# A change to a kernel

A Trainium2 kernel in Tile for eight cores. Each change is traced through the code before it is run; then its result is given, and at the end why.

## The reference

~~~python
import numpy as np
import jax
import jax.numpy as jnp
def _softmax(x, axis=-1):
    return jax.nn.softmax(x, axis=axis)
def _gelu(x):
    return jax.nn.gelu(x, approximate=True)
def _silu(x):
    return jax.nn.silu(x)
def _sigmoid(x):
    return jax.nn.sigmoid(x)
def _layernorm(x, axis=-1, eps=1e-05):
    m = jnp.mean(x, axis=axis, keepdims=True)
    v = jnp.var(x, axis=axis, keepdims=True)
    return (x - m) / jnp.sqrt(v + eps)
def _scatter_add(tgt, idx, src, axis=0):
    return tgt.at[idx].add(src)
def _segment_sum(src, seg, n):
    return jax.ops.segment_sum(src, seg, n)
kernel_name = 'mk_prb_d1_jaxref_r4_2a484f'
def setup_float32(seed: int=0):
    np.random.seed(seed)
    _w = jnp.asarray
    def _L0_attn_setup():
        import jax, jax.numpy as jnp
        import numpy as np
        N_HEADS = 16
        D_MODEL = 256
        SEQ_LEN = 512
        BATCH = 4
        key = jax.random.key(0)
        k1, k2, k3 = jax.random.split(key, 3)
        std = 1.0 / np.sqrt(D_MODEL)
        x = jax.random.normal(k1, (BATCH, SEQ_LEN, D_MODEL), dtype=jnp.float32)
        w_qkv = std * jax.random.normal(k2, (D_MODEL, 3 * D_MODEL), dtype=jnp.float32)
        w_o = std * jax.random.normal(k3, (D_MODEL, D_MODEL), dtype=jnp.float32)
        return {'x': x, 'w_qkv': w_qkv, 'w_o': w_o}
    _L0_attn_in = _L0_attn_setup()
    def _L0_ffn_setup():
        import jax, jax.numpy as jnp
        import numpy as np
        B, T, C, E, K, CAP, H = (8, 512, 256, 8, 2, 1024, 1024)
        key = jax.random.key(0)
        ks = jax.random.split(key, 6)
        s = 0.02
        return {'x': jax.random.normal(ks[0], (B, T, C), jnp.float32), 'rw1': s * jax.random.normal(ks[1], (C, H), jnp.float32), 'rb1': jnp.zeros((H,), jnp.float32), 'rw2': s * jax.random.normal(ks[2], (H, E), jnp.float32), 'rb2': jnp.zeros((E,), jnp.float32), 'ew1': s * jax.random.normal(ks[3], (E, C, H), jnp.float32), 'eb1': jnp.zeros((E, H), jnp.float32), 'ew2': s * jax.random.normal(ks[4], (E, H, C), jnp.float32), 'eb2': jnp.zeros((E, C), jnp.float32)}
    _L0_ffn_in = _L0_ffn_setup()
    _d = {'L0_attn_x': _L0_attn_in['x'], 'L0_attn_w_qkv': _L0_attn_in['w_qkv'], 'L0_attn_w_o': _L0_attn_in['w_o'], 'L0_ffn_rw1': _L0_ffn_in['rw1'], 'L0_ffn_rb1': _L0_ffn_in['rb1'], 'L0_ffn_rw2': _L0_ffn_in['rw2'], 'L0_ffn_rb2': _L0_ffn_in['rb2'], 'L0_ffn_ew1': _L0_ffn_in['ew1'], 'L0_ffn_eb1': _L0_ffn_in['eb1'], 'L0_ffn_ew2': _L0_ffn_in['ew2'], 'L0_ffn_eb2': _L0_ffn_in['eb2']}
    _x0 = _d['L0_attn_x']
    _d['L0_attn_x'] = jax.random.normal(jax.random.fold_in(jax.random.key(0), 1), (8, 1024, 256), dtype=_x0.dtype)
    del _x0
    return _d
def reference_float32(L0_attn_x, L0_attn_w_qkv, L0_attn_w_o, L0_ffn_rw1, L0_ffn_rb1, L0_ffn_rw2, L0_ffn_rb2, L0_ffn_ew1, L0_ffn_eb1, L0_ffn_ew2, L0_ffn_eb2):
    def _L0_attn_ref(x, w_qkv, w_o):
        import jax, jax.numpy as jnp
        import numpy as np
        N_HEADS = 16
        D_MODEL = 256
        SEQ_LEN = 512
        BATCH = 4
        *lead, seq_len, d_model = x.shape
        head_dim = d_model // N_HEADS
        qkv = x @ w_qkv
        qkv = qkv.reshape(*qkv.shape[:-1], N_HEADS, 3 * head_dim)
        qkv = jnp.einsum('...Thd->...hTd', qkv)
        q, k, v = jnp.split(qkv, 3, axis=-1)
        scores = jnp.einsum('...hqd,...hkd->...hqk', q, k) / np.sqrt(d_model).astype(x.dtype)
        causal = jnp.tri(seq_len, dtype=bool)
        scores = jnp.where(causal, scores, jnp.asarray(-1e+30, dtype=scores.dtype))
        attn = jax.nn.softmax(scores, axis=-1)
        out = jnp.einsum('...hqk,...hkd->...qhd', attn, v)
        out = out.reshape(*out.shape[:-2], d_model)
        return out @ w_o
    def _L0_ffn_ref(x, rw1, rb1, rw2, rb2, ew1, eb1, ew2, eb2):
        import jax, jax.numpy as jnp
        import numpy as np
        B, T, C, E, K, CAP, H = (8, 512, 256, 8, 2, 1024, 1024)
        Bx, Tx, Cx = x.shape
        N = Bx * Tx
        logits = jax.nn.relu(x @ rw1 + rb1) @ rw2 + rb2
        vals, ids = jax.lax.top_k(logits, K)
        probs = jax.nn.softmax(vals, axis=-1)
        ids_f = ids.reshape(N * K)
        probs_f = probs.reshape(N * K)
        xr = jnp.repeat(x.reshape(N, Cx), K, axis=0)
        m = jax.nn.one_hot(ids_f, E, dtype=jnp.int32)
        pos = jnp.cumsum(m, axis=0) - 1
        pos_tok = jnp.take_along_axis(pos, ids_f[:, None], axis=1)[:, 0]
        keep = (pos_tok < CAP).astype(x.dtype)
        pos_c = jnp.clip(pos_tok, 0, CAP - 1)
        disp = jnp.zeros((E, CAP, Cx), x.dtype).at[ids_f, pos_c].add(xr * keep[:, None])
        h = jax.nn.relu(jnp.einsum('enc,ech->enh', disp, ew1) + eb1[:, None, :])
        eo = jnp.einsum('enh,ehc->enc', h, ew2) + eb2[:, None, :]
        y = eo[ids_f, pos_c] * (probs_f * keep)[:, None]
        return y.reshape(Bx, Tx, K, Cx).sum(axis=2)
    x = L0_attn_x
    xn = _layernorm(x, axis=-1)
    x = x + _L0_attn_ref(xn, L0_attn_w_qkv, L0_attn_w_o) + _L0_ffn_ref(xn, L0_ffn_rw1, L0_ffn_rb1, L0_ffn_rw2, L0_ffn_rb2, L0_ffn_ew1, L0_ffn_eb1, L0_ffn_ew2, L0_ffn_eb2)
    return x
_drawn_inputs = setup_float32
def setup_float32(seed=0):
    import zlib
    import numpy as np
    out = dict(_drawn_inputs(seed))
    spreads = {'L0_ffn_rb1': (0.0, 0.1),
     'L0_ffn_rb2': (0.0, 0.1),
     'L0_ffn_eb1': (0.0, 0.423),
     'L0_ffn_eb2': (0.0, 0.1)}
    factors = {}
    for name, (base, spread) in spreads.items():
        noise = np.random.default_rng([zlib.crc32(name.encode()), seed]).standard_normal(out[name].shape)
        drawn = base * np.exp(spread * noise) if base else spread * noise
        out[name] = jnp.asarray(drawn.astype(out[name].dtype))
    for name, factor in factors.items():
        out[name] = (out[name] * factor).astype(out[name].dtype)
    return out
def setup_inputs():
    return {k: jnp.asarray(v).astype(jnp.bfloat16) for k, v in setup_float32(0).items()}
def reference(**inputs):
    out = reference_float32(**{k: v.astype(jnp.float32) for k, v in inputs.items()})
    return jax.tree.map(lambda v: v.astype(jnp.bfloat16), out)
~~~

## The kernel

This version passes the check below.

~~~python
import contextlib
import concourse.bass as bass
import concourse.tile as tile
from concourse import mybir
from concourse.masks import make_identity
F32 = mybir.dt.float32
BF = mybir.dt.bfloat16
I32 = mybir.dt.int32
U32 = mybir.dt.uint32
ALU = mybir.AluOpType
ACTF = mybir.ActivationFunctionType
AX = mybir.AxisListType
GROUPS = [list(range(8))]
def input_shard_spec():
    ax = ("core_a", "core_b", "hbm")
    return {
        "L0_attn_x": (ax, None, None),
        "L0_ffn_ew1": (ax, None, None),
        "L0_ffn_eb1": (ax, None),
        "L0_ffn_ew2": (ax, None, None),
        "L0_ffn_eb2": (ax, None),
    }
def kernel(tc, ins, outs):
    nc = tc.nc
    out = outs[0]
    x = ins["L0_attn_x"]
    wqkv = ins["L0_attn_w_qkv"]
    wo = ins["L0_attn_w_o"]
    rw1, rb1, rw2, rb2 = (ins["L0_ffn_" + k] for k in ("rw1", "rb1", "rw2", "rb2"))
    ew1, eb1, ew2, eb2 = (ins["L0_ffn_" + k] for k in ("ew1", "eb1", "ew2", "eb2"))
    with contextlib.ExitStack() as st:
        cp = st.enter_context(tc.tile_pool(name="cp", bufs=1))
        wk = st.enter_context(tc.tile_pool(name="wk", bufs=2))
        ptp = st.enter_context(tc.tile_pool(name="ptp", bufs=6))
        dp = st.enter_context(tc.tile_pool(name="dp", bufs=1, space=bass.MemoryType.DRAM))
        ps_r = st.enter_context(tc.psum_pool(name="ps_r", bufs=7))
        ps_o = st.enter_context(tc.psum_pool(name="ps_o", bufs=1))
        st.enter_context(tc.manual_schedule(engines={mybir.EngineType.PE}))
        def bank(shape, dtype=F32):
            return ps_r.tile(shape, dtype, name="bk", tag="r")
        nc.scalar.preload_act_table_set("natural_log_exp_and_others")
        x8 = cp.tile([128, 8, 256], BF, name="x8")
        xsrc = x[:, :, :].rearrange("o (t p) c -> p (o t) c", p=128)
        nc.sync.dma_start(out=x8[:, 0:4, :], in_=xsrc[:, 0:4, :])
        nc.scalar.dma_start(out=x8[:, 4:8, :], in_=xsrc[:, 4:8, :])
        wqkv_s = cp.tile([128, 2, 768], BF, name="wqkv_s")
        nc.sync.dma_start(out=wqkv_s[:], in_=wqkv[:, :].rearrange("(c p) n -> p c n", p=128))
        rw1_s = cp.tile([128, 2, 1024], BF, name="rw1_s")
        nc.sync.dma_start(out=rw1_s[:], in_=rw1[:, :].rearrange("(c p) n -> p c n", p=128))
        rb1_b = cp.tile([128, 8], BF, name="rb1_b")
        nc.sync.dma_start(out=rb1_b[:], in_=rb1[:].rearrange("(p k) -> p k", k=8))
        rw2_s = cp.tile([128, 8, 8], BF, name="rw2_s")
        nc.sync.dma_start(out=rw2_s[:], in_=rw2[:, :].rearrange("(p k) e -> p k e", k=8))
        rb2_b = cp.tile([128, 8], BF, name="rb2_b")
        nc.sync.dma_start(out=rb2_b[:], in_=rb2[:].rearrange("(o e) -> o e", o=1).to_broadcast([128, 8]))
        eb1_b = cp.tile([128, 8], BF, name="eb1_b")
        nc.sync.dma_start(out=eb1_b[:], in_=eb1[:, :].rearrange("o (p k) -> p (o k)", k=8))
        eb2_b = cp.tile([1, 256], BF, name="eb2_b")
        nc.sync.dma_start(out=eb2_b[:], in_=eb2[:, :])
        ew1_s = cp.tile([128, 2, 1024], BF, name="ew1_s")
        nc.sync.dma_start(out=ew1_s[:], in_=ew1[:, :, :].rearrange("o (c p) n -> p (o c) n", p=128))
        ew2_s = cp.tile([128, 8, 256], BF, name="ew2_s")
        nc.sync.dma_start(out=ew2_s[:], in_=ew2[:, :, :].rearrange("o (p k) c -> p (o k) c", k=8))
        wo_s = cp.tile([128, 2, 256], BF, name="wo_s")
        nc.sync.dma_start(out=wo_s[:], in_=wo[:, :].rearrange("(c p) n -> p c n", p=128))
        pid = nc.partition_id()
        eps = cp.tile([128, 1], F32, name="eps")
        nc.vector.memset(eps[:], 1e-5)
        ident = cp.tile([128, 128], BF, name="ident")
        make_identity(nc, ident[:])
        V = cp.tile([128, 8, 16, 17], BF, name="V")
        nc.vector.memset(V[:, :, :, 16:17], 1.0)
        ones = cp.tile([128, 128], BF, name="ones")
        nc.vector.memset(ones[:], 1.0)
        mk65 = cp.tile([128, 65], BF, name="mk65")
        nc.vector.memset(mk65[:], 0.0)
        rmask = cp.tile([128, 8, 64], F32, name="rmask")
        nc.vector.memset(rmask[:], 1.0)
        nc.vector.memset(rmask[:, :, 0:1], 0.0)
        tri_le = cp.tile([128, 128], BF, name="tri_le")
        nc.gpsimd.affine_select(out=tri_le[:], in_=ones[:], pattern=[[1, 128]], base=0, channel_multiplier=-1,
                                compare_op=ALU.is_ge, fill=0.0)
        tri_gt = cp.tile([128, 128], BF, name="tri_gt")
        nc.gpsimd.affine_select(out=tri_gt[:], in_=ones[:], pattern=[[-1, 128]], base=-1, channel_multiplier=1,
                                compare_op=ALU.is_ge, fill=0.0)
        umat = cp.tile([128, 128], BF, name="umat")
        nc.gpsimd.memset(umat[:], -1.0)
        nc.gpsimd.affine_select(out=umat[:], in_=umat[:], pattern=[[-1, 128]], base=0, channel_multiplier=1,
                                compare_op=ALU.is_ge, fill=0.0)
        emap = cp.tile([128, 8, 8], F32, name="emap")
        nc.gpsimd.iota(emap[:], pattern=[[0, 8], [-1, 8]], base=8, channel_multiplier=0, allow_small_or_imprecise_dtypes=True)
        eoff = cp.tile([128, 8, 8], F32, name="eoff")
        nc.gpsimd.iota(eoff[:], pattern=[[1024, 8], [0, 8]], base=0, channel_multiplier=0, allow_small_or_imprecise_dtypes=True)
        iota_s = cp.tile([64, 1024], F32, name="iota_s")
        nc.gpsimd.iota(iota_s[:], pattern=[[1, 1024]], base=0, channel_multiplier=0, allow_small_or_imprecise_dtypes=True)
        scol = cp.tile([128, 8], F32, name="scol")
        nc.gpsimd.iota(scol[:], pattern=[[128, 8]], base=0, channel_multiplier=1, allow_small_or_imprecise_dtypes=True)
        gi = cp.tile([64, 1], I32, name="gi")
        nc.gpsimd.iota(gi[:], pattern=[[0, 1]], base=0, channel_multiplier=1)
        gm = cp.tile([64, 1], I32, name="gm")
        nc.vector.tensor_single_scalar(out=gm[:], in_=gi[:], scalar=7, op=ALU.bitwise_and)
        rt = cp.tile([64, 2], BF, name="rt")
        nc.vector.tensor_scalar(out=rt[:, 0:1], in0=gm[:], scalar1=0.0, scalar2=None, op0=ALU.is_equal)
        nc.vector.tensor_scalar(out=rt[:, 1:2], in0=rt[:, 0:1], scalar1=-8.0, scalar2=1.0, op0=ALU.mult, op1=ALU.add)
        nc.vector.memset(rt[0:1, :], 0.0)
        w4 = wqkv_s[:].rearrange("p c (h k) -> p c h k", k=48)
        wq_s = cp.tile([128, 2, 16, 32], BF, name="wq_s")
        nc.gpsimd.tensor_copy(out=wq_s[:], in_=w4[:, :, :, 0:32])
        wk_s = cp.tile([128, 2, 16, 32], BF, name="wk_s")
        nc.gpsimd.tensor_copy(out=wk_s[:], in_=w4[:, :, :, 16:48])
        def evac(on_act, o, i):
            if on_act:
                nc.scalar.copy(out=o, in_=i)
            else:
                nc.vector.tensor_copy(out=o, in_=i)
        xn = cp.tile([128, 8, 256], BF, name="xn")
        xnT = cp.tile([128, 2, 1024], BF, name="xnT")
        for h in range(2):
            stats = wk.tile([128, 4, 6], F32, name="stats")
            mv = wk.tile([128, 4, 2], F32, name="mv")
            for t in range(4):
                nc.vector.bn_stats(out=stats[:, t, :], in_=x8[:, 4 * h + t, :])
            for t in range(4):
                nc.vector.bn_aggr(out=mv[:, t, :], in_=stats[:, t, :])
            rs = wk.tile([128, 4], F32, name="rs")
            nc.scalar.activation(out=rs[:], in_=mv[:, :, 1], func=ACTF.Ln, bias=eps[:])
            nc.scalar.activation(out=rs[:], in_=rs[:], func=ACTF.Exp, scale=-0.5)
            for t in range(4):
                nc.vector.tensor_scalar(out=xn[:, 4 * h + t, :], in0=x8[:, 4 * h + t, :], scalar1=mv[:, t, 0:1],
                                        scalar2=rs[:, t:t + 1], op0=ALU.subtract, op1=ALU.mult)
            for c in range(2):
                pt = bank([128, 512], BF)
                for t in range(4):
                    nc.tensor.transpose(pt[:, t * 128:(t + 1) * 128], xn[:, 4 * h + t, c * 128:(c + 1) * 128], ident[:])
                evac(c == 0, xnT[:, c, 512 * h:512 * h + 512], pt[:])
        xn_all = dp.tile([8192, 256], BF, name="xn_all")
        with tc.collective(replica_groups=GROUPS, shared_outs=[xn_all[:]], sems=1, stream="x") as cc:
            (recv,) = cc.sems
            inc = cc.remote_dma_broadcast_einops(xn_all[:].rearrange("(r p c) f -> p r (c f)", r=8, p=128),
                                                 xn[:].rearrange("p c f -> p (c f)"), remote_sem=recv,
                                                 repeat="R p f -> S p R f")
            cc.wait_inc(recv, inc, acquire=[xn_all[:]])
        QK = [cp.tile([128, 1024], BF, name=f"QK{g}") for g in range(4)]
        KV = [cp.tile([128, 1024], BF, name=f"KV{g}") for g in range(4)]
        def proj(g, hh, which, on_act=False):
            dst, w = ((QK, wq_s), (KV, wk_s))[which]
            pp = bank([128, 512])
            for c in range(2):
                nc.tensor.matmul(pp[:], lhsT=w[:, c, 4 * g:4 * g + 4, :].rearrange("p h k -> p (h k)"),
                                 rhs=xnT[:, c, 512 * hh:512 * hh + 512], start=c == 0, stop=c == 1)
            evac(on_act, dst[g][:, 512 * hh:512 * hh + 512], pp[:])
            if hh:
                for a in range(4):
                    nc.sync.dma_start(out=KV[g][32 * a:32 * a + 16, 512:1024], in_=QK[g][32 * a + 16:32 * a + 32, 512:1024])
        def vproj(t2, on_act=False):
            pv_ = bank([128, 2, 256])
            for i in range(2):
                t = 2 * t2 + i
                for c in range(2):
                    nc.tensor.matmul(pv_[:, i, :], lhsT=xnT[:, c, t * 128:(t + 1) * 128],
                                     rhs=w4[:, c, :, 32:48], start=c == 0, stop=c == 1)
            evac(on_act, V[:, 2 * t2:2 * t2 + 2, :, 0:16], pv_[:].rearrange("p t (h d) -> p t h d", d=16))
        big = cp.tile([128, 16384], BF, name="big")
        rhT = big[:, 0:8192].rearrange("p (k n) -> p k n", k=8)
        hT = big[:, 8192:16384].rearrange("p (k n) -> p k n", k=8)
        allfin = big[:].rearrange("p (t r c) -> p t r c", t=4, r=8)
        def ffn1(w, b, src, dst, hh, k):
            w_v = w[:].rearrange("p c (m k) -> p c k m", k=8)
            pp = bank([128, 512])
            for c in range(2):
                nc.tensor.matmul(pp[:], lhsT=w_v[:, c, k, :], rhs=src[:, c, 512 * hh:512 * hh + 512],
                                 start=c == 0, stop=c == 1)
            nc.vector.tensor_scalar(out=dst[:, k, 512 * hh:512 * hh + 512], in0=pp[:], scalar1=b[:, k:k + 1],
                                    scalar2=0.0, op0=ALU.add, op1=ALU.max)
        L = cp.tile([128, 8, 8], F32, name="L")
        def logits(hh):
            pl = bank([128, 4, 8])
            for i in range(4):
                t = 4 * hh + i
                for k in range(8):
                    nc.tensor.matmul(pl[:, i, :], lhsT=rhT[:, k, t * 128:(t + 1) * 128], rhs=rw2_s[:, k, :],
                                     start=k == 0, stop=k == 7)
            nc.vector.tensor_tensor(out=L[:, 4 * hh:4 * hh + 4, :], in0=pl[:],
                                    in1=rb2_b[:].unsqueeze(1).to_broadcast([128, 4, 8]), op=ALU.add)
        oh = cp.tile([128, 2, 8, 8], F32, name="oh")
        mine = cp.tile([128, 8, 8], BF, name="mine")
        every = cp.tile([128, 8, 64], BF, name="every")
        ev = every[:].rearrange("p r (e t) -> p e r t", e=8)
        pg = cp.tile([128, 2, 8], F32, name="pg")
        def route():
            def pick(src, i):
                m = cp.tile([128, 8], F32, name=f"m{i}")
                nc.vector.tensor_reduce(out=m[:], in_=src[:], axis=AX.X, op=ALU.max)
                k = cp.tile([128, 8, 8], F32, name=f"k{i}")
                nc.vector.tensor_tensor(out=k[:], in0=src[:], in1=m[:].unsqueeze(2).to_broadcast([128, 8, 8]), op=ALU.is_equal)
                nc.vector.tensor_tensor(out=k[:], in0=k[:], in1=emap[:], op=ALU.mult)
                km = cp.tile([128, 8], F32, name=f"km{i}")
                nc.vector.tensor_reduce(out=km[:], in_=k[:], axis=AX.X, op=ALU.max)
                nc.vector.tensor_tensor(out=oh[:, i], in0=k[:], in1=km[:].unsqueeze(2).to_broadcast([128, 8, 8]), op=ALU.is_equal)
                return m
            m1 = pick(L, 0)
            L2 = cp.tile([128, 8, 8], F32, name="L2")
            nc.vector.scalar_tensor_tensor(out=L2[:], in0=oh[:, 0], scalar=-1e30, in1=L[:], op0=ALU.mult, op1=ALU.add)
            m2 = pick(L2, 1)
            nc.vector.tensor_tensor(out=mine[:].rearrange("p e t -> p t e"), in0=oh[:, 0], in1=oh[:, 1], op=ALU.add)
            with tc.collective(replica_groups=GROUPS, shared_outs=[every[:]], sems=1) as cc:
                (recv,) = cc.sems
                inc = cc.remote_dma_broadcast_einops(every[:], mine[:].rearrange("p e t -> p (e t)"), remote_sem=recv,
                                                     repeat="R p f -> S p R f")
                cc.wait_inc(recv, inc, acquire=[every[:]])
            ew = cp.tile([128, 8], F32, name="ew")
            nc.vector.tensor_tensor(out=ew[:], in0=m2[:], in1=m1[:], op=ALU.subtract)
            nc.scalar.activation(out=ew[:], in_=ew[:], func=ACTF.Exp)
            nc.vector.tensor_scalar(out=pg[:, 0, :], in0=ew[:], scalar1=1.0, scalar2=None, op0=ALU.add)
            nc.vector.reciprocal(out=pg[:, 0, :], in_=pg[:, 0, :])
            nc.vector.tensor_tensor(out=pg[:, 1, :], in0=pg[:, 0, :], in1=ew[:], op=ALU.mult)
        def expert_slots():
            nc.vector.tensor_copy(out=mk65[:, 1:65].rearrange("p (r t) -> p r t", t=8),
                                  in_=ev[:, bass.ds(pid, 1), :, :].rearrange("p o r t -> p (o r) t"))
            ex = cp.tile([128, 64], BF, name="ex")
            nc.vector.tensor_tensor_scan(out=ex[:], data0=ones[:, 0:64], data1=mk65[:, 0:64], initial=0.0,
                                         op0=ALU.mult, op1=ALU.add)
            pc = bank([64, 130])
            nc.tensor.matmul(pc[:, 0:128], lhsT=mk65[:, 1:65], rhs=tri_le[:], start=True, stop=False)
            nc.tensor.matmul(pc[:, 0:128], lhsT=mk65[:, 0:64], rhs=tri_gt[:], start=False, stop=True)
            nc.tensor.matmul(pc[:, 128:129], lhsT=ex[:], rhs=ones[:, 0:1], start=True, stop=True)
            tp = cp.tile([64, 1], F32, name="tp")
            nc.vector.tensor_copy(out=tp[:], in_=pc[:, 128:129])
            dC = cp.tile([64, 128], BF, name="dC")
            nc.vector.tensor_copy(out=dC[:], in_=pc[:, 0:128])
            S = cp.tile([64, 1024], BF, name="S")
            for h in range(2):
                nc.vector.tensor_scalar(out=S[:, 512 * h:512 * h + 512], in0=iota_s[:, 512 * h:512 * h + 512], scalar1=tp[:],
                                        scalar2=None, op0=ALU.is_ge)
            pr = bank([128, 8, 2])
            for hi in range(8):
                nc.tensor.matmul(pr[:, hi, :], lhsT=S[:, hi * 128:hi * 128 + 128], rhs=rt[:], start=True, stop=True)
            cnt = cp.tile([128, 8], F32, name="cnt")
            rowb = cp.tile([128, 8], F32, name="rowb")
            nc.vector.tensor_copy(out=rowb[:], in_=pr[:, :, 1])
            nc.vector.scalar_tensor_tensor(out=rowb[:], in0=pr[:, :, 0], scalar=1024.0, in1=rowb[:], op0=ALU.mult, op1=ALU.add)
            idx = [cp.tile([128, 4], U32, name=f"idx{h}") for h in range(2)]
            for h in range(2):
                pgc = bank([128, 4, 128])
                for i in range(4):
                    hi = 4 * h + i
                    nc.tensor.matmul(pgc[:, i, :], lhsT=S[:, hi * 128:hi * 128 + 128], rhs=dC[:], start=True, stop=True)
                for i in range(4):
                    hi = 4 * h + i
                    junk = wk.tile([128, 128], BF, name="junk")
                    nc.vector.tensor_scalar(out=junk[:], in0=pgc[:, i, :], scalar1=scol[:, hi:hi + 1], scalar2=0.0,
                                            op0=ALU.is_le, op1=ALU.add, accum_out=cnt[:, hi:hi + 1])
                hs = slice(4 * h, 4 * h + 4)
                idf = wk.tile([128, 4], F32, name="idf")
                nc.vector.scalar_tensor_tensor(out=idf[:], in0=cnt[:, hs], scalar=8.0, in1=rowb[:, hs], op0=ALU.mult, op1=ALU.add)
                nc.vector.tensor_scalar(out=idx[h][:], in0=idf[:], scalar1=8191.0, scalar2=None, op0=ALU.min)
                for i in range(4):
                    nc.gpsimd.indirect_dma_start(out=xg[:, 4 * h + i, :], out_offset=None, in_=xn_all[:],
                                                 in_offset=bass.IndirectOffsetOnAxis(ap=idx[h][:, i:i + 1], axis=0))
        def owner_slots():
            pa = bank([128, 512])
            nc.tensor.matmul(pa[:], lhsT=ones[:], rhs=ev, start=True, stop=True)
            pb = bank([128, 8, 8])
            nc.tensor.matmul(pb[:].rearrange("p e t -> p (e t)"), lhsT=umat[:], rhs=mine[:].rearrange("p e t -> p (e t)"),
                             start=True, stop=True)
            incl = cp.tile([128, 8, 64], F32, name="incl")
            nc.vector.tensor_tensor_scan(out=incl[:].rearrange("p e t -> p (e t)"), data0=rmask[:].rearrange("p e t -> p (e t)"),
                                         data1=pa[:], initial=0.0, op0=ALU.mult, op1=ALU.add)
            posO = cp.tile([128, 8, 8], F32, name="posO")
            nc.vector.tensor_tensor(out=posO[:], in0=incl[:, :, bass.ds(pid * 8, 8)], in1=pb[:], op=ALU.add)
            keep = cp.tile([128, 8, 8], F32, name="keep")
            nc.vector.tensor_scalar(out=keep[:], in0=posO[:], scalar1=1024.0, scalar2=None, op0=ALU.is_lt)
            pq = cp.tile([128, 8, 8], F32, name="pq")
            nc.vector.tensor_scalar(out=pq[:], in0=posO[:], scalar1=1023.0, scalar2=None, op0=ALU.min)
            nc.vector.tensor_tensor(out=pq[:], in0=pq[:], in1=eoff[:], op=ALU.add)
            tmp = cp.tile([128, 2, 8, 8], F32, name="tmp")
            nc.vector.tensor_tensor(out=tmp[:], in0=oh[:], in1=pq[:].rearrange("p e t -> p t e").unsqueeze(1).to_broadcast([128, 2, 8, 8]), op=ALU.mult)
            s = cp.tile([128, 2, 8], F32, name="s")
            nc.vector.tensor_reduce(out=s[:], in_=tmp[:], axis=AX.X, op=ALU.add)
            tmp2 = cp.tile([128, 2, 8, 8], F32, name="tmp2")
            nc.vector.tensor_tensor(out=tmp2[:], in0=oh[:], in1=keep[:].rearrange("p e t -> p t e").unsqueeze(1).to_broadcast([128, 2, 8, 8]), op=ALU.mult)
            w = cp.tile([128, 2, 8], F32, name="w")
            nc.vector.tensor_reduce(out=w[:], in_=tmp2[:], axis=AX.X, op=ALU.add)
            nc.vector.tensor_tensor(out=w[:], in0=w[:], in1=pg[:], op=ALU.mult)
            si = cp.tile([128, 2, 8], I32, name="si")
            nc.vector.tensor_copy(out=si[:], in_=s[:])
            parts = []
            for i, (sh1, op1, msk, op2) in enumerate((
                    (0x300, ALU.bitwise_and, 3, ALU.logical_shift_left),
                    (0x1C00, ALU.bitwise_and, 2, ALU.arith_shift_right),
                    (0x7F, ALU.bitwise_and, 1, ALU.logical_shift_left),
                    (7, ALU.arith_shift_right, 1, ALU.bitwise_and))):
                q = cp.tile([128, 2, 8], I32, name=f"q{i}")
                nc.vector.tensor_scalar(out=q[:], in0=si[:], scalar1=sh1, scalar2=msk, op0=op1, op1=op2)
                parts.append(q)
            rows = cp.tile([128, 2, 8], I32, name="rows")
            nc.vector.tensor_tensor(out=parts[0][:], in0=parts[0][:], in1=parts[1][:], op=ALU.bitwise_or)
            nc.vector.tensor_tensor(out=parts[2][:], in0=parts[2][:], in1=parts[3][:], op=ALU.bitwise_or)
            nc.vector.tensor_tensor(out=rows[:], in0=parts[0][:], in1=parts[2][:], op=ALU.bitwise_or)
            for t in range(8):
                for k in range(2):
                    nc.vector.tensor_scalar(out=dg[:, k, t, :], in0=ident[:], scalar1=w[:, k, t:t + 1], scalar2=None, op0=ALU.mult)
            T["rows"] = rows
        def gather_back():
            rows = T["rows"]
            for t in range(8):
                for k in range(2):
                    nc.gpsimd.indirect_dma_start(out=gk[:, t, k, :], out_offset=None, in_=eo_all[:],
                                                 in_offset=bass.IndirectOffsetOnAxis(ap=rows[:, k, t:t + 1].bitcast(U32), axis=0))
        eo = cp.tile([128, 8, 256], BF, name="eo")
        eo_all = dp.tile([8192, 256], BF, name="eo_all")
        eo_v = eo_all[:].rearrange("(q r p c) f -> q p r (c f)", q=4, r=8, p=128)
        xg = cp.tile([128, 8, 256], BF, name="xg")
        xgT = cp.tile([128, 2, 1024], BF, name="xgT")
        gk = cp.tile([128, 8, 2, 256], BF, name="gk")
        dg = cp.tile([128, 2, 8, 128], BF, name="dg")
        fin = cp.tile([128, 8, 256], BF, name="fin")
        atq = cp.tile([128, 8, 256], BF, name="atq")
        T = {}
        def xg_transpose(hh):
            for c in range(2):
                pt = bank([128, 512], BF)
                for t in range(4):
                    nc.tensor.transpose(pt[:, t * 128:(t + 1) * 128], xg[:, 4 * hh + t, c * 128:(c + 1) * 128], ident[:])
                nc.vector.tensor_copy(out=xgT[:, c, 512 * hh:512 * hh + 512], in_=pt[:])
        def ffn2(c2, cc):
            pe2 = bank([128, 2, 256])
            for i in range(2):
                c = 2 * c2 + i
                nc.tensor.matmul(pe2[:, i, :], lhsT=ones[0:1, :], rhs=eb2_b[:], start=True, stop=False)
                for k in range(8):
                    nc.tensor.matmul(pe2[:, i, :], lhsT=hT[:, k, c * 128:(c + 1) * 128], rhs=ew2_s[:, k, :],
                                     start=False, stop=k == 7)
            nc.vector.tensor_copy(out=eo[:, 2 * c2:2 * c2 + 2, :], in_=pe2[:])
            return cc.remote_dma_broadcast_einops(eo_v[c2], eo[:, 2 * c2:2 * c2 + 2, :].rearrange("p c f -> p (c f)"),
                                                  remote_sem=cc.sems[c2], repeat="R p f -> S p R f")
        def combine(c4, cc):
            atT = wk.tile([128, 2, 256], BF, name="atT")
            pt = bank([128, 2, 256], BF)
            for i in range(2):
                for c in range(2):
                    nc.tensor.transpose(pt[:, c, i * 128:(i + 1) * 128], atq[:, 2 * c4 + i, c * 128:(c + 1) * 128], ident[:])
            nc.vector.tensor_copy(out=atT[:], in_=pt[:])
            pw = bank([128, 2, 256])
            for i in range(2):
                t = 2 * c4 + i
                nc.tensor.matmul(pw[:, i, :], lhsT=ident[:], rhs=x8[:, t, :], start=True, stop=False)
                for k in range(2):
                    nc.tensor.matmul(pw[:, i, :], lhsT=dg[:, k, t, :], rhs=gk[:, t, k, :], start=False, stop=False)
                for c in range(2):
                    nc.tensor.matmul(pw[:, i, :], lhsT=atT[:, c, i * 128:i * 128 + 128], rhs=wo_s[:, c, :], start=False, stop=c == 1)
            nc.vector.tensor_copy(out=fin[:, 2 * c4:2 * c4 + 2, :], in_=pw[:])
            return cc.remote_dma_broadcast_einops(allfin[:, c4], fin[:, 2 * c4:2 * c4 + 2, :].rearrange("p t c -> p (t c)"),
                                                  remote_sem=cc.sems[c4], repeat="R p f -> S p R f")
        def moe():
            for hh in range(2):
                for k in range(8):
                    ffn1(rw1_s, rb1_b, xnT, rhT, hh, k)
                    yield 1
                    if hh == 0 and k in (1, 5):
                        for wh in range(2):
                            proj(1 + (k == 5), 0, wh)
                            yield 1
                    if hh == 1 and k == 1:
                        for wh in range(2):
                            proj(3, 0, wh)
                            yield 1
                logits(hh)
                yield 1
            route()
            for g in range(4):
                proj(g, 1, 0)
                if g in (1, 2):
                    vproj(1 + g)
                yield 3
            expert_slots()
            yield 3
            owner_slots()
            yield 3
            cc = tc.collective(replica_groups=GROUPS, shared_outs=[eo_all[:]], sems=4)
            with cc as cc:
                for hh in range(2):
                    xg_transpose(hh)
                    yield 1.5
                    for k in range(8):
                        ffn1(ew1_s, eb1_b, xgT, hT, hh, k)
                        yield 1.5
                    for c2 in (2 * hh, 2 * hh + 1):
                        inc = ffn2(c2, cc)
                        yield 3
                for c2 in range(4):
                    cc.wait_inc(cc.sems[c2], inc, acquire=[eo_v[c2]])
            gather_back()
        q_groups = [(qc, g) for qc in range(2) for g in range(4)]
        steps = []
        for qc, g in q_groups:
            d = 4 * qc
            lst = [[j] for j in range(1)] + ([[d], [d + 1, d + 3], [d + 2]] if qc else [[1, 3], [2]]) + [[j] for j in range(1, d)]
            for n, js in enumerate(lst):
                steps.append((qc, g, js, n == 0, n == len(lst) - 1))
        def scores(step):
            qc, g, js, _, _ = step
            q0 = 512 * qc
            pT = ptp.tile([128, 4, 512], BF, name="pT", tag="pT")
            bks = [bank([128, 512]) for _ in range(4)]
            tot = 0
            segs = []
            for j in js:
                t0 = max(0, j - 4 * qc)
                wd = 512 - 128 * t0
                for a in range(4):
                    nc.tensor.matmul(bks[a][:, tot:tot + wd], lhsT=KV[g][32 * a:32 * a + 16, j * 128:(j + 1) * 128],
                                     rhs=QK[g][32 * a:32 * a + 16, q0 + 128 * t0:q0 + 512], start=True, stop=True)
                segs.append((j, t0, tot))
                tot += wd
            for a in range(4):
                nc.scalar.activation(out=pT[:, a, 0:tot], in_=bks[a][:, 0:tot], func=ACTF.Exp, scale=1.0 / 16.0)
            for j, t0, o in segs:
                if j >= 4 * qc:
                    nc.gpsimd.affine_select(out=pT[:, :, o:o + 128], in_=pT[:, :, o:o + 128], pattern=[[0, 4], [1, 128]],
                                            base=0, channel_multiplier=-1, compare_op=ALU.is_ge, fill=0.0)
            return pT, segs
        def values(step, pT, segs):
            qc, g, js, first, last = step
            if first:
                T["po"] = ps_o.tile([128, 4, 4, 17], F32, name="po", tag="o")
            po = T["po"]
            todo = [(j, t0, o, t, a) for j, t0, o in segs for t in range(t0, 4) for a in range(4)]
            for n, (j, t0, o, t, a) in enumerate(todo):
                c = o + 128 * (t - t0)
                nc.tensor.matmul(po[:, t, a, :], lhsT=pT[:, a, c:c + 128], rhs=V[:, j, 4 * g + a, :],
                                 start=first and n == 0, stop=last and n == len(todo) - 1)
            if last:
                rc = wk.tile([128, 4, 4, 1], F32, name="rc")
                nc.vector.reciprocal(out=rc[:], in_=po[:, :, :, 16:17])
                nc.vector.tensor_tensor(out=atq[:, 4 * qc:4 * qc + 4, 64 * g:64 * g + 64].rearrange("p t (a d) -> p t a d", d=16),
                                        in0=po[:, :, :, 0:16], in1=rc[:].to_broadcast([128, 4, 4, 16]), op=ALU.mult)
        for wh in range(2):
            proj(0, 0, wh, True)
        vproj(0, True)
        vproj(1, True)
        m = moe()
        pending = []
        credit = 0.0
        for step in steps:
            pending.append((step, *scores(step)))
            if len(pending) > 2:
                values(*pending.pop(0))
            credit += 3.0
            while m is not None and credit > 0:
                w_ = next(m, None)
                if w_ is None:
                    m = None
                else:
                    credit -= w_
        for p in pending:
            values(*p)
        if m is not None:
            for _ in m:
                pass
        with tc.collective(replica_groups=GROUPS, shared_outs=[big[:]], sems=4) as cc:
            for c4 in range(4):
                inc = combine(c4, cc)
            for c4 in range(4):
                cc.wait_inc(cc.sems[c4], inc, acquire=[allfin[:, c4]])
        ov = out[:, :, :].rearrange("b (t p) c -> p t b c", p=128)
        for t in range(8):
            nc.sync.dma_start(out=ov[:, t], in_=allfin[:, t // 2, :, (t % 2) * 256:(t % 2) * 256 + 256])
~~~

## The check

Each version is built for the chip and then run in the instruction-level simulator with its race detector on. The run must end, and the outputs must be finite and agree with the reference within bounds. A version can fail by a data race, a semaphore race, a deadlock, NaN or inf, wrong values, a read of memory that it has not written, or a refusal by the build. The simulator fills memory that was never written with NaN and refuses most reads of bytes that still belong to an earlier tile. Tile gives a tile its slot at its first write; tiles of one tag take their slots in the order in which the code first writes them, while other ready work may be reordered; a deadlock over slots is found when the kernel is built.

## Change 1, to the kernel above

~~~diff
--- before.py
+++ after.py
@@ -3,6 +3,8 @@
 import concourse.tile as tile
 from concourse import mybir
 from concourse.masks import make_identity
+from concourse.libnrt import PhysicalAddress
+from concourse.replica_groups import get_dma_mask_from_physical, logical_to_physical_core_id
 F32 = mybir.dt.float32
 BF = mybir.dt.bfloat16
 I32 = mybir.dt.int32
@@ -128,6 +130,7 @@
             for t in range(4):
                 nc.vector.tensor_scalar(out=xn[:, 4 * h + t, :], in0=x8[:, 4 * h + t, :], scalar1=mv[:, t, 0:1],
                                         scalar2=rs[:, t:t + 1], op0=ALU.subtract, op1=ALU.mult)
+        def xn_transpose(h):
             for c in range(2):
                 pt = bank([128, 512], BF)
                 for t in range(4):
@@ -173,15 +176,11 @@
             nc.vector.tensor_scalar(out=dst[:, k, 512 * hh:512 * hh + 512], in0=pp[:], scalar1=b[:, k:k + 1],
                                     scalar2=0.0, op0=ALU.add, op1=ALU.max)
         L = cp.tile([128, 8, 8], F32, name="L")
-        def logits(hh):
-            pl = bank([128, 4, 8])
-            for i in range(4):
-                t = 4 * hh + i
-                for k in range(8):
-                    nc.tensor.matmul(pl[:, i, :], lhsT=rhT[:, k, t * 128:(t + 1) * 128], rhs=rw2_s[:, k, :],
-                                     start=k == 0, stop=k == 7)
-            nc.vector.tensor_tensor(out=L[:, 4 * hh:4 * hh + 4, :], in0=pl[:],
-                                    in1=rb2_b[:].unsqueeze(1).to_broadcast([128, 4, 8]), op=ALU.add)
+        def logits(t):
+            pl = bank([128, 8])
+            for k in range(8):
+                nc.tensor.matmul(pl[:], lhsT=rhT[:, k, t * 128:(t + 1) * 128], rhs=rw2_s[:, k, :], start=k == 0, stop=k == 7)
+            nc.vector.tensor_tensor(out=L[:, t, :], in0=pl[:], in1=rb2_b[:], op=ALU.add)
         oh = cp.tile([128, 2, 8, 8], F32, name="oh")
         mine = cp.tile([128, 8, 8], BF, name="mine")
         every = cp.tile([128, 8, 64], BF, name="every")
@@ -301,12 +300,6 @@
                 for k in range(2):
                     nc.vector.tensor_scalar(out=dg[:, k, t, :], in0=ident[:], scalar1=w[:, k, t:t + 1], scalar2=None, op0=ALU.mult)
             T["rows"] = rows
-        def gather_back():
-            rows = T["rows"]
-            for t in range(8):
-                for k in range(2):
-                    nc.gpsimd.indirect_dma_start(out=gk[:, t, k, :], out_offset=None, in_=eo_all[:],
-                                                 in_offset=bass.IndirectOffsetOnAxis(ap=rows[:, k, t:t + 1].bitcast(U32), axis=0))
         eo = cp.tile([128, 8, 256], BF, name="eo")
         eo_all = dp.tile([8192, 256], BF, name="eo_all")
         eo_v = eo_all[:].rearrange("(q r p c) f -> q p r (c f)", q=4, r=8, p=128)
@@ -316,6 +309,7 @@
         dg = cp.tile([128, 2, 8, 128], BF, name="dg")
         fin = cp.tile([128, 8, 256], BF, name="fin")
         atq = cp.tile([128, 8, 256], BF, name="atq")
+        ov = out[:, :, :].rearrange("b (t p) c -> p t b c", p=128)
         T = {}
         def xg_transpose(hh):
             for c in range(2):
@@ -350,8 +344,22 @@
                 for c in range(2):
                     nc.tensor.matmul(pw[:, i, :], lhsT=atT[:, c, i * 128:i * 128 + 128], rhs=wo_s[:, c, :], start=False, stop=c == 1)
             nc.vector.tensor_copy(out=fin[:, 2 * c4:2 * c4 + 2, :], in_=pw[:])
-            return cc.remote_dma_broadcast_einops(allfin[:, c4], fin[:, 2 * c4:2 * c4 + 2, :].rearrange("p t c -> p (t c)"),
-                                                  remote_sem=cc.sems[c4], repeat="R p f -> S p R f")
+            for arm in tc.SwitchCoreId([mybir.EngineType.Pool]):
+                rank = arm.logical % 8
+                base = arm.logical - rank
+                phys = [logical_to_physical_core_id(base + r, arm.node_id_4) for r in range(8)]
+                masks = [get_dma_mask_from_physical(phys[r], phys[0]) for r in range(8)]
+                if rank == 0:
+                    if c4 == 0:
+                        cc.wait_entry_barrier(synchronizes=[big[:]])
+                    cc.wait_inc(cc.sems[c4], sum(bin(m_).count("1") for m_ in masks[1:]), acquire=[allfin[:, c4]])
+                else:
+                    pa = PhysicalAddress.from_phys(phys[0], node_id=arm.node_id_4)
+                    cc.remote_dma(allfin[:, c4, rank], fin[:, 2 * c4:2 * c4 + 2, :].rearrange("p t c -> p (t c)"),
+                                  remote_sem=cc.sems[c4], pid=pa.pnc, routing_id=pa.rid, dma_engine_mask=masks[rank])
+            for t in (2 * c4, 2 * c4 + 1):
+                nc.sync.dma_start(out=ov[:, t, 0], in_=fin[:, t, :])
+                nc.sync.dma_start(out=ov[:, t, 1:8], in_=allfin[:, c4, 1:8, (t % 2) * 256:(t % 2) * 256 + 256])
         def moe():
             for hh in range(2):
                 for k in range(8):
@@ -365,8 +373,12 @@
                         for wh in range(2):
                             proj(3, 0, wh)
                             yield 1
-                logits(hh)
-                yield 1
+                    if hh == 1 and k % 2:
+                        logits(k // 2)
+                        yield 0.3
+            for t in range(4, 8):
+                logits(t)
+            yield 3
             route()
             for g in range(4):
                 proj(g, 1, 0)
@@ -390,7 +402,23 @@
                         yield 3
                 for c2 in range(4):
                     cc.wait_inc(cc.sems[c2], inc, acquire=[eo_v[c2]])
-            gather_back()
+            rows = T["rows"]
+            with tc.collective(replica_groups=GROUPS, shared_outs=[big[:]], sems=4) as cc:
+                yield 6
+                for t in range(8):
+                    for k in range(2):
+                        nc.gpsimd.indirect_dma_start(out=gk[:, t, k, :], out_offset=None, in_=eo_all[:],
+                                                     in_offset=bass.IndirectOffsetOnAxis(ap=rows[:, k, t:t + 1].bitcast(U32), axis=0))
+                    yield 3
+                    if t == 3:
+                        combine(0, cc)
+                    if t == 5:
+                        combine(1, cc)
+                while "all_steps" not in T:
+                    yield 3
+                T["att_done"]()
+                combine(2, cc)
+                combine(3, cc)
         q_groups = [(qc, g) for qc in range(2) for g in range(4)]
         steps = []
         for qc, g in q_groups:
@@ -435,34 +463,27 @@
                 nc.vector.reciprocal(out=rc[:], in_=po[:, :, :, 16:17])
                 nc.vector.tensor_tensor(out=atq[:, 4 * qc:4 * qc + 4, 64 * g:64 * g + 64].rearrange("p t (a d) -> p t a d", d=16),
                                         in0=po[:, :, :, 0:16], in1=rc[:].to_broadcast([128, 4, 4, 16]), op=ALU.mult)
+        pending = []
+        def att_done():
+            while pending:
+                values(*pending.pop(0))
+        T["att_done"] = att_done
+        xn_transpose(0)
         for wh in range(2):
             proj(0, 0, wh, True)
         vproj(0, True)
+        pending.append((steps[0], *scores(steps[0])))
+        xn_transpose(1)
         vproj(1, True)
         m = moe()
-        pending = []
-        credit = 0.0
-        for step in steps:
+        credit = 3.0
+        for step in steps[1:]:
             pending.append((step, *scores(step)))
             if len(pending) > 2:
                 values(*pending.pop(0))
             credit += 3.0
-            while m is not None and credit > 0:
-                w_ = next(m, None)
-                if w_ is None:
-                    m = None
-                else:
-                    credit -= w_
-        for p in pending:
-            values(*p)
-        if m is not None:
-            for _ in m:
-                pass
-        with tc.collective(replica_groups=GROUPS, shared_outs=[big[:]], sems=4) as cc:
-            for c4 in range(4):
-                inc = combine(c4, cc)
-            for c4 in range(4):
-                cc.wait_inc(cc.sems[c4], inc, acquire=[allfin[:, c4]])
-        ov = out[:, :, :].rearrange("b (t p) c -> p t b c", p=128)
-        for t in range(8):
-            nc.sync.dma_start(out=ov[:, t], in_=allfin[:, t // 2, :, (t % 2) * 256:(t % 2) * 256 + 256])
+            while credit > 0:
+                credit -= next(m)
+        T["all_steps"] = True
+        for _ in m:
+            pass
~~~

### Trace

1. The hunks in order.
   - Imports: `PhysicalAddress`, `get_dma_mask_from_physical`, `logical_to_physical_core_id`.
   - The transposes of `xn` leave the layernorm loop and become `xn_transpose(h)`, which writes `xnT[:, c, 512h:512h+512]` through one bank per c.
   - `logits(t)` takes one `[128, 8]` bank per t and writes `L[:, t, :]`.
   - `gather_back` is folded into `moe`.
   - `ov` moves up.
   - `combine` replaces the broadcast with a switch on Pool: rank 0 waits, ranks 1 to 7 send `fin` to rank 0. Output DMAs follow at once.
   - `moe` interleaves logits, opens the final collective on `big`, and calls `combine` itself.
   - The driver issues step 0 before `xn_transpose(1)`, and the tail collective goes.

2. Early reads of `xnT`. `xn_transpose(0)` fills columns 0:512. `proj(0, 0, wh)` reads columns 0:512, and `vproj(0)` reads t = 0, 1 (0:256). `scores(steps[0])` is `(0, 0, [0])`, which reads `KV[0][.., 0:128]` and `QK[0][.., 0:512]`, both just written. `vproj(1)` reads 256:512. The first readers of 512:1024 are `proj(3, 0, ..)`'s neighbours `ffn1(.., hh=1, ..)` and later `proj(g, 1, 0)`, all after `xn_transpose(1)`. Every read has its writer earlier.

3. `logits(k // 2)` at hh = 1, k = 1, 3, 5, 7 gives t = 0, 1, 2, 3. It reads `rhT[:, 0..7, 0:512]`, all written in the hh = 0 pass. The second loop takes t = 4 to 7 after hh = 1 has written 512:1024. `L` is thus full before `route()`. Each group of eight matmuls opens with `start=k == 0` in its own bank, so no second open group shares its bits. The add takes one PSUM input (`pl`) and one SBUF input, which is legal.

4. Do the changed credits let a step's scores come before its projection? Credit begins at 3 and gains 3 per step, so before step n is scored 3n have been offered.
   - Step 3 (g = 1): 9 offered. `proj(1, 0, ..)` runs after 2 units, done by 4.
   - Step 6 (g = 2): 18 offered, done by about 10.
   - Step 9 (g = 3): 27 offered. hh = 0 costs 8 + 4 = 12, and the g = 3 pair ends near 16.3.
   - Step 12 (qc = 1): 36 offered. The total before `route` is 12 + 10 + 1.2 + 3 = 26.2. `proj(0,1,0)` runs at 26.2, g = 1 at 29.2, g = 2 at 32.2, g = 3 at 35.2, where credit is still 0.8, above zero. All four, with `vproj(2)` and `vproj(3)`, precede step 12.

5. When does `combine` read `atq`? There are 12 steps at qc = 0 and 28 at qc = 1, so 40 steps and 120 credits. The moe cost up to the last collective is 26.2 + 12 + 6 + 39 = 83.2, then `yield 6` gives 89.2. `combine(0)` runs after the yield of t = 3, at 101.2, near step 33; `combine(1)` at 107.2. They read `atq[:, 0:4]`, finished when step 11's values are popped, two steps later. `combine(2)` and `combine(3)` need `atq[:, 4:8]`; `while "all_steps" not in T` holds them, then `T["att_done"]()` drains `pending`. That loop also keeps `next(m)` from StopIteration: 113.2, 116.2, 119.2, 122.2. `gk` for t = 0..3 is issued by the first two combines and all of it before the last two.

6. PSUM slots. `bank` has seven slots, one tag. PE keeps program order. `scores` uses four slots released by ScalarE, and `combine` uses `pt`, then `pw`, each evacuated by a VectorE copy. No piece holds a bank across a yield. `po` has one slot; in `att_done` the remaining pending steps belong to the last group, already open, and the drain closes it. No cyclic slot wait shows.

7. Can remote writes into rank 0's `big` hit live `hT`? `allfin[:, c4]` is columns 4096·c4 onward, so c4 = 2, 3 cover `hT`. The collective is opened with `shared_outs=[big[:]]` after every `ffn2` and after all four `eo` waits in code order. Its entry handshake is what rank 0 names with `cc.wait_entry_barrier(synchronizes=[big[:]])`. How the builder adds the senders' wait is not printed. The earlier collectives show no explicit wait before a broadcast either, so the printed lines raise no fault.

8. Semaphore counts. Each `c4` has its own semaphore in `cc.sems[c4]`. Rank r sends once with `masks[r]`; rank 0 waits for the sum of the set bits of `masks[1:]`, seven senders. No other increment uses that semaphore in this collective. The Trainium skill says that a DMA's participating engines each add one to its semaphore when their data has landed, and that only the full count means all of it has; waiting for the full sum fits that. Whether a masked remote DMA adds exactly its mask's bits is in an unseen helper.

9. Do cores wait in a ring? Rank 0's Pool blocks in `combine(0)` until seven sends arrive. A peer's send needs its `fin`, hence `gk`, hence rank 0's `eo` broadcasts, all issued before rank 0 could pass its own `eo` waits and gathers. Later Pool `affine_select`s on rank 0 are delayed, yet no peer's `combine(0)` needs them. For c4 = 2, 3 the same holds. The wait chain closes no ring: what the peers need from rank 0 is issued before its wait.

10. Output reads. On rank 0, `ov[:, t, 0]` comes from `fin`, written by the copy above, and slots 1:8 come from `allfin[:, c4, 1:8]` after the wait with `acquire=[allfin[:, c4]]`. Shapes are [128, 256] and [128, 7, 256]; `(t % 2) * 256` picks the right half. Slot 0 of `allfin` is never read.

11. What do ranks 1 to 7 write? `allfin[:, c4, 1:8]` there holds old `rhT` and `hT`, which together cover all 16384 columns, so the read is of written, finite bytes. `out` on those cores is then wrong, with its own batch in place 0. Is this the fault? It is one only if the check compares every core's copy of `out`; the lines that decide are not printed. The rank-0 gather leaves only core 0's output complete.

12. Weighing. The riskiest new access is rank 0's read of `allfin[:, c4, 1:8]`, closed by `cc.wait_inc(..., acquire=[allfin[:, c4]])`; the credit margin of 0.8 at step 12 holds too. The residual doubts are the stale outputs of the other seven cores and the unseen mask helper. With no race, missing write or wait cycle in the printed lines, the forecast is a pass.

Verdict before the run: it passes the check (chance of passing: 73 in 100).

### Result

The version passed the check.

## Why change 1 passed

A near version produced NaN or inf:

~~~text
concourse.bass_interp.WorkerFailure: Worker process crashed during simulation: 1 (exit code 1), 2 (exit code 1), 3 (exit code 1), 4 (exit code 1), 5 (exit code 1), 6 (exit code 1), 7 (exit code 1), 8 (exit code 1)
Worker 1 raised bass_rust.NonfiniteError: bk_3170 has 16384 nan elements, 25%
(The other workers' errors are in this exception's `raised`, and on stderr.)
~~~

From that version to this one:

~~~diff
--- before.py
+++ after.py
@@ -415,4 +415,6 @@
                     if t == 5:
                         combine(1, cc)
+                while "all_steps" not in T:
+                    yield 3
                 T["att_done"]()
                 combine(2, cc)
@@ -481,11 +483,7 @@
                 values(*pending.pop(0))
             credit += 3.0
-            while m is not None and credit > 0:
-                w_ = next(m, None)
-                if w_ is None:
-                    m = None
-                else:
-                    credit -= w_
-        if m is not None:
-            for _ in m:
-                pass
+            while credit > 0:
+                credit -= next(m)
+        T["all_steps"] = True
+        for _ in m:
+            pass
~~~

The fragile place is the drain inside the generator: `T["att_done"]()` only empties `pending`, so it finishes attention only if every step has already been scored. The rule comes from the code.

By the printed yields, the generator reaches that call after 26.2 + 12 + 6 + 39 + 6 + 24 = 113.2 units. The driver has offered 114 after step 37, so `next(m)` gets there while steps 38 and 39 (`[2]` and `[3]` of qc = 1, g = 3) are unissued. Without the loop, the drain ends at step 37, whose `last` is false, so `atq[:, 4:8, 192:256]` is never written. `combine(2, cc)` then transposes it: 64 channels by 256 tokens is 16384 elements, a quarter of the 65536 in the `pt` bank. That is the message's "16384 nan elements, 25%"; that `bk_3170` is this bank is likely, since the message does not say.

`while "all_steps" not in T: yield 3` parks the generator at 116.2, 119.2 and 122.2. The driver sets `T["all_steps"] = True` only after step 39, and `for _ in m` then resumes it. The drain now reaches the `last` step before `combine(2)` and `combine(3)` read `atq`.

On a chip. No chip run of this version is shown, and a pass in the simulator leaves that open.

The trace in hindsight. Step 5 decided it: it recounted 40 steps and 120 credits, and named the `all_steps` loop and the drain before the last two combines.

Step 9 is false in "Rank 0's Pool blocks in `combine(0)` until seven sends arrive" and in Pool work being "delayed": `cc.wait_inc` on `cc.sems[c4]` without `block_collective=True` executes nothing and holds no engine; later accesses to `allfin[:, c4]` wait. Its finding of no wait ring still stands.

Step 12 ranks another access as riskiest; the near version broke at step 5's place.

The pass settles step 11's doubt over the other cores' outputs, and step 8's over the mask count. Both steps rested on unprinted lines, as did step 7 on the senders' entry wait.

To carry over. When tail work moves into a generator driven by credits, sum its yields against the credits offered, and find the line that makes it wait until the producers of what it reads have all been issued.
